# A change to a kernel

A Trainium2 kernel in raw Bass for eight cores. Each change is traced through the code before it is run; then its result is given, and at the end why.

## The inputs

The reference program's inputs, by name, type and shape, before any split over the cores:

~~~text
L0_attn_hidden_states: float32 [1, 2048, 256]
L0_attn_q_w: float32 [256, 256]
L0_attn_q_b: float32 [256]
L0_attn_k_w: float32 [256, 256]
L0_attn_k_b: float32 [256]
L0_attn_v_w: float32 [256, 256]
L0_attn_v_b: float32 [256]
L0_attn_o_w: float32 [256, 256]
L0_attn_o_b: float32 [256]
L0_ffn_w_gate: float32 [256, 1024]
L0_ffn_w_up: float32 [256, 1024]
L0_ffn_w_down: float32 [1024, 256]
L1_attn_Wq: float32 [256, 2048]
L1_attn_bq: float32 [2048]
L1_attn_Wk: float32 [256, 2048]
L1_attn_bk: float32 [2048]
L1_attn_Wv: float32 [256, 2048]
L1_attn_bv: float32 [2048]
L1_attn_Wo: float32 [2048, 256]
L1_attn_bo: float32 [256]
L1_ffn_Wg: float32 [16, 256]
L1_ffn_W1: float32 [16, 176, 256]
L1_ffn_W3: float32 [16, 176, 256]
L1_ffn_W2: float32 [16, 256, 176]
L1_ffn_Ws1: float32 [352, 256]
L1_ffn_Ws3: float32 [352, 256]
L1_ffn_Ws2: float32 [256, 352]
~~~

## The kernel

This version passes the check below. Parts that the changes do not touch are left out, as marked.

~~~python
import math
from contextlib import ExitStack
import concourse.bass as bass
from concourse import mybir
F32 = mybir.dt.float32
FR = mybir.dt.float32r
BF16 = mybir.dt.bfloat16
ALU = mybir.AluOpType
ACT = mybir.ActivationFunctionType
AX = mybir.AxisListType
CORES = 8
P = 128
T = 2048
D = 256
KT = D // P
NT = T // P
CH = 512
NCH = T // CH
TC = CH // P
INTER0 = 1024
NI0 = INTER0 // P
# ... lines 22 to 30 left out
NH = 16
HD = 128
R = NT
OWN = NT * R
SCALE = float(1.0 / (HD ** 0.5))
NEG = -1.0e30
HG = P // R
QP = 2
E = 16
G = 4
INTER1 = 176
SHARED = 352
ROWS = E * INTER1 + SHARED
# ... lines 44 to 49 stand in the diff
SBUF_START, SBUF_END = 16512, 229344
def addresses():
    at, a = {}, SBUF_START
    for name, kb in (("w0h", 32), ("w0l", 32), ("xTh", 16), ("xTl", 16), ("acc", 16), ("qkh", 32), ("qkl", 32), ("o32", 2), ("cst", 4),
                     ("stg", 12), ("resid", 2), ("ident", 0.5), ("xoh", 2), ("xol", 2), ("small", 0)):
        at[name] = a
        a += int(kb * 1024)
    a = at["qkh"]
# ... lines 58 to 62 left out
AT = addresses()
def build(nc, d, ctab, out):
    with ExitStack() as top:
        def sem(name):
            return top.enter_context(nc.semaphore(name))
# ... lines 68 to 74 stand in the diff
        m["causal"] = nc.alloc_sbuf_tensor_at("causal", [P, P], F32, offset=AT["o32"])
        layer0(nc, d, m, sem)
        attention_and_outputs(nc, d, m, ctab, out, sem)
def run_of(nc, at):
    def place(name, shape, dt):
        a = at[0]
        at[0] += -(-math.prod(shape[1:]) * (2 if dt == BF16 else 4) // 32) * 32
# ... lines 82 to 94 stand in the diff
    hsh, hsl, qp, ab, sg, cnt, win, ks, mnk, hh0, hh1, xn = [nc.alloc_sbuf_tensor_at(n, s, t, offset=AT[n]) for n, s, t in (
        ("hsh", [P, 4, CH], FR), ("hsl", [P, 4, CH], FR), ("qp", [P, KT, T], F32), ("ab", [P, 4, CH], F32), ("sg", [P, 2, CH], F32),
        ("cnt", [P, 4, CH], BF16), ("win", [P, 6, CH], BF16), ("ks", [P, TC, D], F32), ("mnk", [P, TC, D], F32),
        ("hh0", [P, 4, CH], F32), ("hh1", [P, 4, CH], F32), ("xn", [P, 2, TC, D], F32))]
    small = run_of(nc, [AT["small"]])
    ksum, bkv, bo, bd, hdb, mv, rstd, bst, nb, bqc, bq1, nbq, ones, eps, bq = [small(n, s, t) for n, s, t in (
        ("ksum", [P, TC // 2, D], F32), ("bkv", [P, 2 * D], F32), ("bo0", [P, D], F32), ("bd", [P, P], F32), ("hdb", [P, KT, P], FR),
        ("mv", [P, NT, 2], F32), ("rstd", [P, NT], F32), ("bst", [P, NT, 6], F32), ("nb1", [P, NT], F32), ("bqc", [P, KT], F32), ("bq1", [P, KT], F32),
        ("nbq", [P, KT], F32), ("ones", [P, L0_HEADS // KT], F32), ("eps", [P, 1], F32), ("bq", [P, QP], F32))]
    hh = (hh0, hh1)
# ... lines 105 to 115 left out
    zr = bkv
    mo32 = nc.alloc_sbuf_tensor_at("mo32", [P, KT, D], F32, offset=AT["w0h"] + OFF_Q * 4)
    zrs = [x[:, OFF_KV:OFF_KV + CH] for x in (wh, wl)]
    at32 = nc.alloc_sbuf_tensor_at("at32", [P, KT, CH], F32, offset=AT["w0h"] + (OFF_KV + CH) * 4)
# ... lines 120 to 126 stand in the diff
    GU_PIECE, DN_PIECE, LAST = 2, 6, len(PIECES)
    def key_columns(x):
        return x.rearrange("p (k c) -> p k c", k=KT)[:, :, 0:D]
    def piece(x, k):
        return key_columns(x[:, OFF_KV:OFF_O]) if k == 1 else x[:, PIECES[k][0]:PIECES[k][1]]
    def staged(k):
        s = stg[:, k % STAGES, :]
        return s[:, 0:KT * D].rearrange("p (k c) -> p k c", k=KT) if k == 1 else s[:, 0:PIECES[k][1] - PIECES[k][0]]
    x_in = [sem(f"a_x_in{n}") for n in range(NCH + 1)]
# ... lines 136 to 153 stand in the diff
    for n in range(1, NCH):
# ... lines 155 to 161 stand in the diff
        return slice(n * CH, (n + 1) * CH)
    def tiles(n):
        return slice(n * TC, (n + 1) * TC)
    def key_tiles(n, j):
        return ps[:, pair("k", n) + j, :].rearrange("p (t d) -> p t d", d=D)
    def token_tile(t):
        return (t // (NT // 2)) * 3 * QW + t % (NT // 2) * D
# ... lines 169 to 183 stand in the diff
        return g // 2 * 3 + g % 2 + 1
    with nc.Block() as block:
        @block.sync
        def _(sp):
            def x_load(a, b, k):
                sp.dma_start(acc[:, a:b, :], d["x"][a * P:b * P].rearrange("(t p) d -> p t d", p=P)).then_inc(x_in[k], 16)
            def w_load(k):
                if k >= STAGES:
                    sp.wait_ge(w_hi, k - STAGES + 1)
                    sp.wait_ge(w_lo, k - STAGES + 1)
                sp.dma_start(staged(k), piece(d["w0"], k)).then_inc(w_in[k % STAGES], 16)
            for k in range(2):
                x_load(k * TC // 2, (k + 1) * TC // 2, k)
# ... lines 197 to 204 stand in the diff
            w_load(2)
            sp.dma_start(bo[:], d["bo0"].partition_broadcast(P)).then_inc(c_in, 16)
            sp.dma_start(bd[:], d["bd"]).then_inc(c_in, 16)
            sp.dma_start(heads.rearrange("p k x -> p (k x)"), d["heads"]).then_inc(c_in, 16)
            sp.dma_start(bq[:], d["bq1"]).then_inc(c_in, 16)
            sp.dma_start(wv0, d["w0"][:, OFF_KV:OFF_O].rearrange("p (k c) -> p k c", k=KT)[:, :, D:2 * D]).then_inc(c_in, 16)
            sp.dma_start(wo0, d["w0"][:, OFF_O:OFF_GU].rearrange("p (k c) -> p k c", k=KT)).then_inc(c_in, 16)
            for k in range(3, LAST):
                w_load(k)
            def after_pieces(k):
                sp.wait_ge(w_hi, k + 1)
                sp.wait_ge(w_lo, k + 1)
            def key_weights(k):
                sp.dma_start(stg[:, WKST[k], :], d["wk"][:, k * STAGE:(k + 1) * STAGE]).then_inc(wk_in[k], 16)
            after_pieces(LAST - 2)
            sp.dma_start(wqst, d["wq"]).then_inc(wq_in, 16)
# ... lines 221 to 223 left out
            sp.wait_ge(wq_hi, 1)
            sp.wait_ge(wq_lo, 1)
            key_weights(2)
            sp.wait_ge(hd_rdy, 1)
            def own(n):
                sp.wait_ge(y_add, n + 1)
                for j in range(n * TC, (n + 1) * TC):
                    sp.dma_start(resid[(j % HG) * R:(j % HG + 1) * R, j // HG, :], acc[0:P:CORES, j, :]).then_inc(own_in[n], 16)
            for n in range(3):
                own(n)
# ... lines 234 to 241 stand in the diff
        @block.tensor
        def _(pe):
            def pair_free(kind, n):
                at = ring.index((kind, n)) - 3
                if at < 0:
                    return
                was, k = ring[at]
                if was == "turn":
                    pe.wait_ge(xl_rdy, (k + 1) * KT)
                elif was == "q":
                    pe.wait_ge(qf_rdy, (k + 1) * KT)
                elif was == "k":
                    pe.wait_ge(ks_rdy, (k + 1) * TC // 2)
                elif was == "gu":
                    pe.wait_ge(h_rdy, k + 1)
                elif was == "bc":
                    pe.wait_ge(at_rdy, k + 1)
# ... lines 259 to 265 stand in the diff
                pair_free("turn", n)
                for k in range(KT):
                    for j in range(TC):
                        pe.wait_ge(xn_rdy, n * TC + j + 1)
                        e = nc.tensor.transpose(ps[:, pair("turn", n) + k, j * P:(j + 1) * P], xns[n][:, j, k * P:(k + 1) * P], ident[:])
# ... lines 271 to 288 stand in the diff
                    pe.wait_ge(w_hi, 2)
                    pe.wait_ge(w_lo, 2)
                for j in range(TC):
                    i = 0
                    for k in range(KT):
                        for a, b in PARTS:
                            o, t = OFF_KV + k * 2 * D, n * CH + j * P
# ... lines 296 to 306 left out
            def key_sum():
                pe.wait_ge(ksum_rdy, 2 * NCH)
                pe.wait_ge(set_rdy, 1)
# ... lines 310 to 314 left out
            def values():
                pe.wait_ge(kx_rdy, 1)
                pe.wait_ge(c_in, 96)
                for h in range(KT):
                    for k in range(KT):
                        e = nc.tensor.matmul(ps[:, 0, h * D:(h + 1) * D], wv0[:, k, h * P:(h + 1) * P], kx[:, k, :], start=k == 0, stop=False,
                                             skip_group_check=True)
# ... lines 322 to 326 left out
            def denominators():
                pe.wait_ge(kz_rdy, 1 + KT)
                pe.wait_ge(qf_rdy, NCH * KT)
# ... lines 330 to 339 left out
            def gate_up(n, i):
                u = n * NI0 + i
                pair_free("gu", u)
                if n == 0:
                    pe.wait_ge(w_hi, GU_PIECE + i // 2 + 1)
                    pe.wait_ge(w_lo, GU_PIECE + i // 2 + 1)
# ... lines 346 to 353 left out
            def down(n, s):
# ... lines 355 to 358 left out
                        pe.wait_ge(mo_rdy, 1)
                        pe.wait_ge(zr_hi, 1)
                if n == 0:
# ... lines 362 to 376 stand in the diff
                pe.wait_ge(hd_rdy, 1)
                pe.wait_ge(zr_hi, 2)
                pe.wait_ge(zr_lo, 1)
                z = slice(n * ZB, (n + 1) * ZB)
                for k in range(KT):
                    for i in range(2):
                        e = nc.tensor.matmul(ps[:, pair("bc", n) + k, :], hdb[z, k, :], zrs[i][z, :], start=i == 0, stop=i == 1)
                e.then_inc(zb_ps, 1)
            def project(n):
# ... lines 386 to 391 left out
                e.then_inc(y_ps, 1)
            def second_turn(n):
                pair_free("turn2", n)
                for k in range(KT):
                    for j in range(TC):
                        pe.wait_ge(xn2_rdy, n * TC + j + 1)
                        e = nc.tensor.transpose(ps[:, pair("turn2", n) + k, j * P:(j + 1) * P], acc[:, n * TC + j, k * P:(k + 1) * P], ident[:])
                    e.then_inc(xT2_ps, 1)
            def own_queries(n):
                pair_free("lq", n)
# ... lines 402 to 428 stand in the diff
            queries(0)
            turn(1)
# ... lines 431 to 452 left out
            for n in range(1, NCH):
# ... lines 454 to 466 left out
                gate_up(n, 6)
                gate_up(n, 7)
# ... lines 469 to 476 stand in the diff
            key_fold(1)
            second_turn(3)
            key_fold(2)
# ... lines 480 to 486 stand in the diff
            def weights_hi(k):
                act.wait_ge(w_in[k % STAGES], 16 * (k // STAGES + 1))
                nc.scalar.activation(piece(wh, k), staged(k), ACT.Copy).then_inc(w_hi, 1)
            def root(k):
                r = rstd[:, ROOTS[k] * TC:ROOTS[k + 1] * TC]
                act.wait_ge(var_rdy, k + 1)
                nc.scalar.activation(r, r, ACT.Sqrt).then_inc(sqrt_rdy, 1)
            def input_hi(n):
                for k in range(KT):
                    act.wait_ge(xT_ps, n * KT + k + 1)
                    nc.scalar.activation(xTh[:, k, cols(n)], ps[:, pair("turn", n) + k, :], ACT.Copy).then_inc(xh_rdy, 1)
            def query_relu(n):
                if n == 0:
                    act.wait_ge(nbq_rdy, 2)
                for h in range(KT):
                    act.wait_ge(q_ps, n * KT + h + 1)
                    nc.scalar.activation(qp[:, h, cols(n)], ps[:, pair("q", n) + h, :], ACT.Relu, bias=nbq[:, h:h + 1], scale=-1.0).then_inc(minq_rdy, 1)
            def query_exp(n):
                act.wait_ge(minq_rdy, (n + 1) * KT)
                nc.scalar.activation(qp[:, :, cols(n)], qp[:, :, cols(n)], ACT.Exp, scale=-1.0).then_inc(expq_rdy, 1)
# ... lines 507 to 514 left out
            def silu(n, i):
# ... lines 516 to 519 left out
                nc.scalar.activation(sg[:, i % 2, :], ps[:, pair("gu", u), :], ACT.Silu).then_inc(sg_rdy, 1)
            def magnitude(n, i):
# ... lines 522 to 524 left out
                if u == 0:
                    act.wait_ge(kx_ps, 2)
                    act.wait_ge(ksum_rdy, 4)
                    act.wait_ge(kf_rdy, NCH)
                nc.scalar.activation(ab[:, i % 4, :], hh[i // 4][:, i % 4, :], ACT.Abs).then_inc(ab_rdy, 1)
            def kept_hi(g):
                if g:
                    act.wait_ge(y_ps, downs(g - 1))
                else:
                    act.wait_ge(mo_ps, 1)
                for k in range(4):
                    act.wait_ge(hm_rdy, g * 4 + k + 1)
                    nc.scalar.activation(hsh[:, k, :], hh[g % 2][:, k, :], ACT.Copy).then_inc(hs_hi, 1)
# ... lines 538 to 540 left out
            def second_norm(n):
                act.wait_ge(own_in[n], 16 * TC)
                act.wait_ge(rstd2_rdy, 2 * n + 2)
                for t in range(n * TC, (n + 1) * TC):
                    nc.scalar.activation(acc[:, t, :], acc[:, t, :], ACT.Identity, bias=nb[:, t:t + 1], scale=rstd[:, t:t + 1]).then_inc(xn2_rdy, 1)
            def second_input_hi(n):
# ... lines 547 to 571 stand in the diff
                    nc.scalar.activation(key_out(qkh, h), keyed(h), ACT.Copy).then_inc(qk_hi, 1)
            root(0)
# ... lines 574 to 600 left out
            act.wait_ge(c_in, 96)
            nc.scalar.activation(hdb[:], heads, ACT.Copy).then_inc(hd_rdy, 1)
# ... lines 603 to 606 left out
            act.wait_ge(kx_ps, NCH)
            nc.scalar.activation(kx.rearrange("p k d -> p (k d)"), ps[:, 0, :], ACT.Copy).then_inc(kx_rdy, 1)
            silu(0, 4)
            weights_hi(7)
            act.wait_ge(set_rdy, 2)
            act.wait_ge(z_ps, 2)
            nc.scalar.activation(zr[:], ps[:, 1, :], ACT.Identity, bias=eps[:, 0:1]).then_inc(zr_hi, 1)
# ... lines 614 to 616 left out
            nc.scalar.activation(mo32[:].rearrange("p k o -> p (k o)"), ps[:, 0, :], ACT.Copy).then_inc(mo_rdy, 1)
# ... lines 618 to 621 left out
            act.wait_ge(wq_in, 16)
            nc.scalar.activation(wqs[0], wqst, ACT.Copy).then_inc(wq_hi, 1)
# ... lines 624 to 626 left out
            nc.scalar.activation(zrs[0], zr[:], ACT.Copy).then_inc(zr_hi, 1)
            for n in range(1, NCH):
# ... lines 629 to 645 left out
                silu(n, 7)
                magnitude(n, 6)
# ... lines 648 to 669 stand in the diff
            def weights_lo(k):
                pool.wait_ge(w_hi, k + 1)
                pool.wait_ge(w_lo, k)
                nc.gpsimd.tensor_tensor(piece(wl, k), staged(k), piece(wh, k).bitcast(F32), ALU.subtract).then_inc(w_lo, 1)
            def key_sums(n):
                pool.wait_ge(kf_rdy, n + 1)
                half = [kss[n][:, a:a + TC // 2, :] for a in (0, TC // 2)]
                if n == 0:
                    nc.gpsimd.tensor_tensor(ksum[:], half[0], half[1], ALU.add).then_inc(ksum_rdy, 2)
                else:
                    for a in range(2):
                        pool.wait_ge(ksum_rdy, 2 * n + a)
                        nc.gpsimd.tensor_tensor(ksum[:], ksum[:], half[a], ALU.add).then_inc(ksum_rdy, 1)
            def output_bias(n):
# ... lines 684 to 693 stand in the diff
                pool.wait_ge(xn_hi, n + 1)
                nc.gpsimd.tensor_tensor(tokens(1, n), acc[:, tiles(n), :], tokens(0, n).bitcast(F32), ALU.subtract).then_inc(xn_lo, 1)
            nc.gpsimd.memset(ones[:], 1.0).then_inc(set_rdy, 1)
            nc.gpsimd.memset(eps[:], 1e-6).then_inc(set_rdy, 1)
# ... lines 698 to 709 left out
            nc.gpsimd.tensor_tensor(zrs[1], zr[:], zrs[0].bitcast(F32), ALU.subtract).then_inc(zr_lo, 1)
            pool.wait_ge(wq_hi, 1)
            nc.gpsimd.tensor_tensor(wqs[1], wqst, wqs[0].bitcast(F32), ALU.subtract).then_inc(wq_lo, 1)
# ... lines 713 to 728 stand in the diff
                for t in range(n * TC, (n + 1) * TC):
                    dve.wait_ge(x_in[t * 2 // TC if n == 0 else n + 1], 16)
                    nc.vector.bn_stats(bst[:, t, :], acc[:, t, :]).then_inc(st_rdy, 1)
                dve.wait_ge(st_rdy, (2 * n + 1) * TC)
                for t in range(n * TC, (n + 1) * TC):
                    nc.vector.bn_aggr(mv[:, t, :], bst[:, t, :]).then_inc(st_rdy, 1)
            def variance(k):
                a, b = ROOTS[k] * TC, ROOTS[k + 1] * TC
                dve.wait_ge(st_rdy, 2 * b)
                nc.vector.tensor_scalar(rstd[:, a:b], mv[:, a:b, 1], 1e-5, None, ALU.add).then_inc(var_rdy, 1)
            def scale(k):
                a, b = ROOTS[k] * TC, ROOTS[k + 1] * TC
                dve.wait_ge(sqrt_rdy, k + 1)
                nc.vector.reciprocal(rstd[:, a:b], rstd[:, a:b]).then_inc(rstd_rdy, 1)
                dve.wait_ge(rstd_rdy, k + 1)
            def norm(n):
                for t in range(n * TC, (n + 1) * TC):
                    nc.vector.tensor_scalar(xns[n][:, t % TC, :], acc[:, t, :], mv[:, t, 0:1], rstd[:, t:t + 1], ALU.subtract, ALU.mult).then_inc(xn_rdy, 1)
            def input_lo(n):
                for k in range(KT):
                    dve.wait_ge(xh_rdy, n * KT + k + 1)
                    nc.vector.tensor_tensor(xTl[:, k, cols(n)], ps[:, pair("turn", n) + k, :], xTh[:, k, cols(n)].bitcast(F32), ALU.subtract).then_inc(xl_rdy, 1)
            def query_features(n):
                dve.wait_ge(expq_rdy, n + 1)
                for h in range(KT):
# ... lines 754 to 759 stand in the diff
            def key_features(n):
                dve.wait_ge(expk_rdy, n + 1)
                nc.vector.scalar_tensor_tensor(kss[n], kss[n], 1.0, mnks[n % 2], ALU.add, ALU.max).then_inc(kf_rdy, 1)
            def weights_lo(k):
                dve.wait_ge(w_hi, k + 1)
                dve.wait_ge(w_lo, k)
                nc.vector.tensor_tensor(piece(wl, k), staged(k), piece(wh, k).bitcast(F32), ALU.subtract).then_inc(w_lo, 1)
            def member(n, i):
                u = n * NI0 + i
                dve.wait_ge(sg_rdy, u + 1)
                dve.wait_ge(gu_ps, u + 1)
                if i % 4 == 0 and u >= NI0:
                    dve.wait_ge(hs_hi, u - 4)
                    dve.wait_ge(hs_lo, u - 4)
# ... lines 774 to 780 left out
                nc.vector.tensor_tensor(hh[i // 4][:, i % 4, :], sg[:, i % 2, :], ps[:, pair("gu", u) + 1, :], ALU.mult).then_inc(h_rdy, 1)
            def compare(g):
                dve.wait_ge(ab_rdy, g * 4 + 4)
                for a, c, o in ((0, 3, 0), (1, 2, 3), (2, 1, 5)):
                    nc.vector.tensor_tensor(win[:, o:o + c, :], ab[:, a:a + 1, :].broadcast_to([P, c, CH]), ab[:, a + 1:4, :], ALU.is_ge).then_inc(win_rdy, 1)
            def count(g):
# ... lines 787 to 791 left out
                nc.vector.tensor_tensor(cnt[:, 0:2, :], win[:, 1:4:2, :], win[:, 2:5:2, :], ALU.add).then_inc(cnt_rdy, 1)
                nc.vector.tensor_tensor(cnt[:, 2:4, :], win[:, 1:3, :], win[:, 3:5, :], ALU.add).then_inc(cnt_rdy, 1)
                dve.wait_ge(cnt_rdy, g * 4 + 2)
                nc.vector.tensor_tensor(cnt[:, 0:4:3, :], cnt[:, 0:4:3, :], win[:, 0:6:5, :], ALU.add).then_inc(cnt_rdy, 1)
                nc.vector.tensor_tensor(cnt[:, 1:3, :], cnt[:, 1:3, :], win[:, 0:6:5, :], ALU.subtract).then_inc(cnt_rdy, 1)
# ... lines 797 to 801 left out
            def kept_lo(g):
                for k in range(4):
                    dve.wait_ge(hs_hi, g * 4 + k + 1)
                    nc.vector.tensor_tensor(hsl[:, k, :], hh[g % 2][:, k, :], hsh[:, k, :].bitcast(F32), ALU.subtract).then_inc(hs_lo, 1)
            def second_add(n):
                dve.wait_ge(y_ps, 3 * n + 3)
                dve.wait_ge(bo_add, n + 1)
                a = acc[:, tiles(n), :].rearrange("p a b -> p (a b)")
                nc.vector.tensor_tensor(a, a, ps[:, 0:2, :].rearrange("p a b -> p (a b)"), ALU.add).then_inc(y_add, 1)
            def second_statistics(n):
# ... lines 812 to 818 left out
                nc.vector.tensor_scalar(rstd[:, tiles(n)], mv[:, tiles(n), 1], 1e-5, None, ALU.add).then_inc(var2_rdy, 1)
# ... lines 820 to 825 left out
            def second_input_lo(n):
                for k in range(KT):
                    dve.wait_ge(xT2_hi, n * KT + k + 1)
                    nc.vector.tensor_tensor(xTl[:, k, cols(n)], ps[:, pair("turn2", n) + k, :], xTh[:, k, cols(n)].bitcast(F32), ALU.subtract).then_inc(xT2_lo, 1)
            def divide(n):
                dve.wait_ge(zb_ps, n + 1)
                if n:
                    dve.wait_ge(y_ps, 3 * n)
                else:
# ... lines 835 to 847 stand in the diff
                    nc.vector.tensor_tensor(key_out(qkl, h), keyed(h), key_out(qkh, h).bitcast(F32), ALU.subtract).then_inc(qk_lo, 1)
            def within_heads():
                dve.wait_ge(c_in, 96)
# ... lines 851 to 861 left out
            variance(0)
            scale(0)
# ... lines 864 to 870 stand in the diff
            variance(1)
            scale(1)
# ... lines 873 to 917 left out
            for n in range(1, NCH):
# ... lines 919 to 938 left out
                member(n, 7)
                compare(2 * n + 1)
# ... lines 941 to 959 stand in the diff
        "xTh", "xTl", "wh", "wl", "qkh", "qkl", "xoh", "xol", "resid", "ident", "ps")]
    HJ = NT // 2 - 1
    steps = [[(HJ, 0), (HJ, 1)]]
    for g in range(2):
        for j in range(HJ):
            pair = [(j, g), (2 * HJ - j, g)]
            steps.append(pair if j % TC == 0 else pair[::-1])
        steps.append([(NT - 1, g)])
# ... lines 968 to 982 left out
    NW = 4
    WC = NH * D // NW
    HW = NH // NW
# ... lines 986 to 991 left out
    HSLOTS = 4
# ... lines 993 to 1009 left out
    xT, w, qk, pt = (xTh, xTl), (wh, wl), (qkh, qkl), (pth, ptl)
    (c_bf, s_ps, mx_rdy, nb_rdy, ex_rdy, sum_rdy, ri_rdy, pT_ps, pt_hi, pt_lo, pv_ps, o_rdy, oT_ps, oT_hi, oT_lo) = [sem("t_" + s) for s in (
# ... lines 1012 to 1018 left out
    wgh = small("wgh", [P, KT, E], FR)
    wgl = small("wgl", [P, KT, E], FR)
    cb = small("cb", [P, MT, E + 1], F32)
    tie = small("tie", [P, E, E], F32)
    lg, ex, sc, mk, rk = [small(n, [P, MT, E], F32) for n in ("lg", "ex", "sc", "mk", "rk")]
    m1 = small("m1", [P, MT], F32)
# ... lines 1025 to 1031 stand in the diff
    y = free[:, STAGED * UW + 2 * OWN:STAGED * UW + 2 * OWN + MT * D]
    e0, e1 = [cst[:, x:x + 2, :].rearrange("p s (a b) -> p s a b", b=E) for x in (0, 2)]
    wv = [[(w[:, 2 * QW:3 * QW] if h < NH // 2 else w[:, QW:2 * QW]).rearrange("p (h x) -> p h x", h=NH // 2)[:, h % (NH // 2), :] for h in range(NH)]
          for w in (wh, wl)]
    wo = [[w[:, q:q + QW].rearrange("p (h x) -> p h x", h=NH // 2)[:, h % (NH // 2), :] for h in range(NH) for q in (h // (NH // 2) * 3 * QW,)]
          for w in (wh, wl)]
    starts = [q * QW + k * UW for q in (2, 1, 0, 3) for k in range(2)]
    ring = [[w[:, o:o + UW] for o in starts] for w in (wh, wl)]
    oT, o, xo, hp = (qkh, qkl), (oh, ol), (xoh, xol), (hh, hl)
    w_in = [sem(f"o_w_in{k}") for k in range(2 * STAGED)]
    cw_in = [sem(f"o_cw_in{k}") for k in range(CSLOTS)]
    (perm_in, yt_rdy, b_in, xo_rdy, w_hi, w_lo, wg_hi, wg_lo, lg_ps, mx_set, rex_rdy, r_v, cb_rdy, cT_set, cT_ps, cT_rdy, ct_out,
     v_ps, o_hi, o_lo, wo_ps, u_ps, sg_rdy, h_rdy, hc_rdy, h_hi, h_lo, dn_ps, bo_add, y_rdy, stored) = [sem("o_" + s) for s in (
# ... lines 1045 to 1075 left out
    def flat(a, b):
        return ps[:, 0:TC, :].rearrange("p a b -> p (a b)")[:, a:b]
    def exps(i, end):
        return cumx[i] + sum(a < end for _, a, _ in PIECES[i])
    def turned(c):
        return 4 + c % 2
# ... lines 1082 to 1088 stand in the diff
            sp.dma_start(wg[:], d["wg"]).then_inc(b_in, 16)
            sp.dma_start(bv[:], d["bv1"]).then_inc(b_in, 16)
            sp.dma_start(bo1[:], d["bo1"].partition_broadcast(P)).then_inc(b_in, 16)
            sp.dma_start(perm[:], d["perm"]).then_inc(perm_in, 16)
            sp.dma_start(tie[:].rearrange("p a b -> p (a b)"), d["tie"].partition_broadcast(P)).then_inc(b_in, 16)
            def weights_in(k):
                earlier = [x for x in range(k) if slot(x) == slot(k)]
                if earlier:
                    sp.wait_ge(w_hi, earlier[-1] + 1)
                    sp.wait_ge(w_lo, earlier[-1] + 1)
# ... lines 1099 to 1103 left out
            def combine_in(u):
                if u >= CSLOTS:
                    sp.wait_ge(hc_rdy, u - CSLOTS + 1)
                for e, a, b in owners(u):
                    sp.dma_start(cst[a:b, u % CSLOTS, :], ctab[e].partition_broadcast(b - a)).then_inc(cw_in[u % CSLOTS], 16)
# ... lines 1109 to 1127 left out
        def _(pe):
            def scores(i, c):
                if i:
                    pe.wait_ge(ex_rdy, exps(i - 1, (c // 2 + 1) * PAIR))
                for u, j, g, at in STEP_SECS[i]:
                    a, b = max(at * P, c * CH), min((at + j + 1) * P, (c + 1) * CH)
                    if a >= b:
                        continue
                    tok, w = a - at * P, max(b - a, 2 * P)
                    ends = b == (at + j + 1) * P
# ... lines 1138 to 1145 stand in the diff
                            pe.wait_ge(c_bf, 2)
                        e = nc.tensor.matmul(flat(b - P, b), idb[:], czb[:], start=False, stop=True, skip_group_check=True)
                if c % 2:
                    e.then_inc(s_ps, 1)
            def turn(i, c):
                pe.wait_ge(ex_rdy, exps(i, (c + 1) * CH))
# ... lines 1152 to 1194 left out
            def head(h):
                if h % HW == 0:
                    pe.wait_ge(w_hi, h // HW + 1)
                    pe.wait_ge(w_lo, h // HW + 1)
                if h >= NH // 2:
                    pe.wait_ge(oT_hi, count)
                    pe.wait_ge(oT_lo, count)
                if h >= HBANKS:
                    pe.wait_ge(o_lo, h - HBANKS + 1)
                i = 0
# ... lines 1205 to 1211 stand in the diff
                pe.wait_ge(o_hi, h + 1)
                pe.wait_ge(o_lo, h + 1)
                if h % HW == 0:
                    pe.wait_ge(w_hi, NW + h // HW + 1)
                    pe.wait_ge(w_lo, NW + h // HW + 1)
                for t in range(MT):
                    for i, (a, b) in enumerate(PARTS):
# ... lines 1219 to 1227 left out
            def up(u):
                pe.wait_ge(w_hi, 2 * NW + u + 1)
                pe.wait_ge(w_lo, 2 * NW + u + 1)
# ... lines 1231 to 1249 left out
            pe.wait_ge(m["qk_hi"], NH)
            pe.wait_ge(m["qk_lo"], NH)
# ... lines 1252 to 1292 left out
        def _(act):
# ... lines 1294 to 1300 left out
            def hi(i, c):
# ... lines 1302 to 1304 left out
                nc.scalar.activation(pth[:, c * TC:(c + 1) * TC, :], ps[:, turned(c), :].rearrange("p (t x) -> p t x", x=P),
                                     ACT.Copy).then_inc(pt_hi, 1)
            def out_normed(u):
# ... lines 1308 to 1311 left out
                nc.scalar.activation(o32[:, u % 2, :], ps[:, 6 + u % 2, 0:D], ACT.Copy, scale=ri[:, u:u + 1]).then_inc(o_rdy, 1)
            def out_hi(u, j, g):
                act.wait_ge(oT_ps, u + 1)
                nc.scalar.activation(place(qkh, j, g), ps[:, 6 + u % 2, D:2 * D].rearrange("p (k x) -> p k x", k=KT), ACT.Copy).then_inc(oT_hi, 1)
            def weights_hi(k):
# ... lines 1317 to 1320 left out
                elif 0 <= u < 4:
                    act.wait_ge(v_ps, NH // 2 if u < 2 else NH)
# ... lines 1323 to 1326 left out
                nc.scalar.activation(split_at(k)[0], staged(k), ACT.Copy).then_inc(w_hi, 1)
            def head_hi(h):
                act.wait_ge(v_ps, h + 1)
                nc.scalar.activation(oh[:, h, :], ps[:, head_bank(h), 0:OWN], ACT.Identity, bias=bv[:, h:h + 1]).then_inc(o_hi, 1)
            def silu(u):
# ... lines 1332 to 1334 left out
                nc.scalar.activation(sg[:, u % 2, :], ps[:, bank(u), 0:OWN], ACT.Silu).then_inc(sg_rdy, 1)
            def hidden_hi(u):
                act.wait_ge(hc_rdy, u + 1)
                if u >= HSLOTS:
                    act.wait_ge(dn_ps, u - HSLOTS + 1)
                nc.scalar.activation(hh[:, u % HSLOTS, :], weighted(u), ACT.Copy).then_inc(h_hi, 1)
            act.wait_ge(m["causal_in"], 16)
            nc.scalar.activation(czb[:], m["causal"][:], ACT.Copy).then_inc(c_bf, 1)
            nc.scalar.activation(idb[:], ident[:], ACT.Copy).then_inc(c_bf, 1)
            for x in range(len(PIECES[0])):
                exp(0, x)
            for i in range(N):
                if i == 0:
                    act.wait_ge(b_in, 64)
                    nc.scalar.activation(wgh[:], wg[:], ACT.Copy).then_inc(wg_hi, 1)
# ... lines 1350 to 1352 left out
                if i == TABLE:
                    act.wait_ge(cT_ps, 1)
                    nc.scalar.activation(cT[:], ps[:, CT, 0:OWN], ACT.Copy).then_inc(cT_rdy, 1)
# ... lines 1356 to 1385 left out
            for t in range(MT):
                act.wait_ge(wo_ps, t + 1)
                nc.scalar.activation(o32[:, t, :], ps[:, Y + t, 0:D], ACT.Copy).then_inc(yt_rdy, 1)
# ... lines 1389 to 1412 left out
        def _(dve):
# ... lines 1414 to 1417 left out
            def bias(i, q):
# ... lines 1419 to 1639 left out
~~~

## The check

Each version is built for the chip and then run in the instruction-level simulator with its race detector on. The run must end, and the outputs must be finite and agree with the reference within bounds. A version can fail by a data race, a semaphore race, a deadlock, NaN or inf, wrong values, a read of memory that it has not written, or a refusal by the build. The simulator fills memory that was never written with NaN and refuses most reads of bytes that still belong to an earlier tile.

## Change 1, to the kernel above

~~~diff
--- before.py
+++ after.py
@@ -44,6 +44,7 @@
 NI1 = -(-ROWS // P)
 UW = 3 * D
 PARTS = ((0, 0), (0, 1), (1, 0))
+LATE = ((0, 0), (1, 0), (0, 1))
 STAGES = 3
 STAGE = 1024
 QW = W0_COLS // 4
@@ -68,7 +69,7 @@
         m = {"ps": top.enter_context(nc.psum_tensor("ps", [P, 8, CH], F32))}
         m["wh"], m["wl"], m["xTh"], m["xTl"], m["acc"] = [nc.alloc_sbuf_tensor_at(n, s, t, offset=AT[n]) for n, s, t in (
             ("w0h", [P, W0_COLS], FR), ("w0l", [P, W0_COLS], FR), ("xTh", [P, KT, T], FR), ("xTl", [P, KT, T], FR), ("acc", [P, NT, D], F32))]
-        m["qkh"], m["qkl"] = [nc.alloc_sbuf_tensor_at(n, [P, KT, NT, 2 * P], FR, offset=AT[n]) for n in ("qkh", "qkl")]
+        m["qkh"], m["qkl"] = [nc.alloc_sbuf_tensor_at(n, [P, 2, KT, NT, P], FR, offset=AT[n]) for n in ("qkh", "qkl")]
         m["stg"], m["resid"], m["ident"] = [nc.alloc_sbuf_tensor_at(n, s, F32, offset=AT[n]) for n, s in (
             ("stg", [P, STAGES, STAGE]), ("resid", [P, OWN // P, D]), ("ident", [P, P]))]
         m["xoh"], m["xol"] = [nc.alloc_sbuf_tensor_at(n, [P, KT, OWN], FR, offset=AT[n]) for n in ("xoh", "xol")]
@@ -82,13 +83,17 @@
         assert at[0] <= SBUF_END
         return nc.alloc_sbuf_tensor_at(name, shape, dt, offset=a)
     return place
+def half_of(h):
+    return 1 - h // HG
 def first_scores(nc, m):
-    n = 0
-    for k in range(KT):
-        for a, b in PARTS:
-            qk, x = (m["qkh"], m["qkl"])[a], (m["xTh"], m["xTl"])[b]
-            nc.tensor.matmul(m["ps"][:, 0, :], qk[:, k, NT // 2 - 1, 0:P], x[:, k, 0:CH], start=n == 0, stop=n == KT * len(PARTS) - 1)
-            n += 1
+    for c in range(2):
+        n = 0
+        for k in range(KT):
+            for a, b in PARTS:
+                qk, x = (m["qkh"], m["qkl"])[a], (m["xTh"], m["xTl"])[b]
+                nc.tensor.matmul(m["ps"][:, c, :], qk[:, half_of(0), k, NT // 2 - 1, :], x[:, k, c * CH:(c + 1) * CH],
+                                 start=n == 0, stop=n == KT * len(PARTS) - 1 and c == 0, skip_group_check=True)
+                n += 1
 def layer0(nc, d, m, sem):
     acc, resid, wh, wl, ident, ps, stg, xTh, xTl, qkh, qkl = [m[k] for k in (
         "acc", "resid", "wh", "wl", "ident", "ps", "stg", "xTh", "xTl", "qkh", "qkl")]
@@ -120,7 +125,7 @@
     wqst, wqs = stg[:, 0, 0:KT * QP * P], [m[x][:].rearrange("p k x -> p (k x)") for x in ("xoh", "xol")]
     ROOTS = (0, 1, 2, NCH)
     WKST = (1, 2, 0, 1)
-    WK = (QW + 3 * STAGE, 3 * QW, 3 * QW + STAGE, QW + 3 * STAGE)
+    lq32 = nc.alloc_sbuf_tensor_at("lq32", [P, 3, STAGE], F32, offset=AT["w0h"] + QW * 4)
     w, x, hs, qk = (wh, wl), (xTh, xTl), (hsh, hsl), (qkh, qkl)
     HW = NH // 4
     PIECES = [(OFF_Q, OFF_KV), None] + [(o, o + STAGE) for o in range(OFF_GU, W0_COLS, STAGE)]
@@ -136,18 +141,18 @@
     w_in = [sem(f"a_w_in{k}") for k in range(STAGES)]
     wk_in = [sem(f"a_wk_in{k}") for k in range(4)]
     own_in = [sem(f"a_own_in{n}") for n in range(NCH)]
-    (id_in, b_in, c_in, wq_in, causal_in, st_rdy, var_rdy, sqrt_rdy, rstd_rdy, w_hi, w_lo, wq_hi, wq_lo, wk_hi, wk_lo, set_rdy, hd_rdy, xn_rdy, bo_add,
+    (id_in, b_in, bk_in, c_in, wq_in, causal_in, st_rdy, var_rdy, sqrt_rdy, rstd_rdy, w_hi, w_lo, wq_hi, wq_lo, set_rdy, hd_rdy, xn_rdy, bo_add,
      xT_ps, xh_rdy, xl_rdy, q_ps, nbq_rdy, minq_rdy, expq_rdy, qf_rdy, k_ps, ks_rdy, mink_rdy, expk_rdy, kf_rdy, ksum_rdy,
      kx_ps, kx_rdy, z_ps, kz_rdy, kvT_ps, kvm_rdy, z_rdy, zr_hi, zr_lo, mo_ps, mo_rdy,
      g_ps, gu_ps, sg_rdy, h_rdy, ab_rdy, win_rdy, cnt_rdy, hm_rdy, hs_hi, hs_lo, y_ps, y_add, zb_ps, at_rdy,
      st2_rdy, var2_rdy, sqrt2_rdy, rstd2_rdy, xn2_rdy, xT2_ps, xT2_hi, xT2_lo, xn_hi, xn_lo,
-     lq_ps, lq_hi, lq_lo, qk_ps, qk_hi, qk_lo) = [sem("a_" + s) for s in (
-         "id_in b_in c_in wq_in causal_in st_rdy var_rdy sqrt_rdy rstd_rdy w_hi w_lo wq_hi wq_lo wk_hi wk_lo set_rdy hd_rdy xn_rdy bo_add "
+     lq_ps, lq_rdy, qk_ps, qk_hi, qk_lo) = [sem("a_" + s) for s in (
+         "id_in b_in bk_in c_in wq_in causal_in st_rdy var_rdy sqrt_rdy rstd_rdy w_hi w_lo wq_hi wq_lo set_rdy hd_rdy xn_rdy bo_add "
          "xT_ps xh_rdy xl_rdy q_ps nbq_rdy minq_rdy expq_rdy qf_rdy k_ps ks_rdy mink_rdy expk_rdy kf_rdy ksum_rdy "
          "kx_ps kx_rdy z_ps kz_rdy kvT_ps kvm_rdy z_rdy zr_hi zr_lo mo_ps mo_rdy "
          "g_ps gu_ps sg_rdy h_rdy ab_rdy win_rdy cnt_rdy hm_rdy hs_hi hs_lo y_ps y_add zb_ps at_rdy "
          "st2_rdy var2_rdy sqrt2_rdy rstd2_rdy xn2_rdy xT2_ps xT2_hi xT2_lo xn_hi xn_lo "
-         "lq_ps lq_hi lq_lo qk_ps qk_hi qk_lo").split()]
+         "lq_ps lq_rdy qk_ps qk_hi qk_lo").split()]
     m["qk_hi"], m["qk_lo"], m["causal_in"] = qk_hi, qk_lo, causal_in
     ring = [("turn", 0), ("q", 0), ("turn", 1), ("k", 0), ("q", 1), ("gu", 0), ("turn", 2), ("k", 1), ("q", 2), ("gu", 1), ("turn", 3), ("k", 2), ("q", 3),
             ("gu", 2), ("k", 3), ("gu", 3), ("gu", 4), ("gu", 5), ("gu", 6), ("gu", 7)]
@@ -155,7 +160,7 @@
         u = n * NI0
         ring += [("gu", u), ("gu", u + 1)] + ([("turn2", n - 2)] if n >= 2 else [("bc", 0)])
         ring += [("gu", u + 2), ("gu", u + 3), ("gu", u + 4), ("bc", n), ("gu", u + 5), ("gu", u + 6), ("gu", u + 7)]
-    ring += [("lq", 0), ("lq", 1), ("turn2", 2), ("qk", 0), ("qk", 2), ("lq", 2), ("qk", 4), ("qk", 6), ("turn2", 3), ("qk", 8), ("qk", 10), ("lq", 3), ("qk", 12), ("qk", 14)]
+    ring += [("lq", 0), ("lq", 1), ("qk", 0), ("qk", 2), ("turn2", 2), ("lq", 2), ("qk", 4), ("qk", 6), ("turn2", 3), ("qk", 8), ("qk", 10), ("lq", 3), ("qk", 12), ("qk", 14)]
     def pair(kind, n):
         return 2 + 2 * (ring.index((kind, n)) % 3)
     def cols(n):
@@ -169,15 +174,12 @@
     def tokens(part, n):
         a = token_tile(n * TC)
         return w[part][:, a:a + TC * D].rearrange("p (t d) -> p t d", d=D)
-    def query_slot(n):
-        return QW + n % 3 * STAGE
-    def query_out(part, n, p):
-        a = query_slot(n)
-        return w[part][:, a:a + STAGE].rearrange("p (x r) -> p x r", r=QP)[:, :, p]
+    def query_out(n, p):
+        return lq32[:, n % 3, :].rearrange("p (x r) -> p x r", r=QP)[:, :, p]
     def key_bank(h):
         return pair("qk", h // 2 * 2) + h % 2
     def key_out(a, h):
-        return a[:, :, :, h * R:(h + 1) * R]
+        return a[:, half_of(h), :, :, h % HG * R:(h % HG + 1) * R]
     def keyed(h):
         return ps[:, key_bank(h), :].rearrange("p (k j r) -> p k j r", k=KT, r=R)
     def downs(g):
@@ -197,8 +199,8 @@
             sp.dma_start(ident[:], d["ident"]).then_inc(id_in, 16)
             w_load(0)
             sp.dma_start(bqc[:], d["bq0"]).then_inc(b_in, 16)
-            sp.dma_start(bkv[:], d["bkv0"].partition_broadcast(P)).then_inc(b_in, 16)
             x_load(TC, 2 * TC, 2)
+            sp.dma_start(bkv[:], d["bkv0"].partition_broadcast(P)).then_inc(bk_in, 16)
             w_load(1)
             for n in range(2, NCH):
                 x_load(n * TC, (n + 1) * TC, n + 1)
@@ -234,8 +236,7 @@
             sp.wait_ge(cnt_rdy, 2 * NCH * 4)
             sp.dma_start(m["causal"][:], d["causal"]).then_inc(causal_in, 16)
             own(3)
-            sp.wait_ge(wk_hi, 1)
-            sp.wait_ge(wk_lo, 1)
+            sp.wait_ge(qk_ps, HW)
             key_weights(3)
             for n in range(NCH):
                 sp.wait_ge(own_in[n], 16 * TC)
@@ -259,7 +260,7 @@
                 elif was == "turn2":
                     pe.wait_ge(xT2_lo, (k + 1) * KT)
                 elif was == "lq":
-                    pe.wait_ge(lq_lo, (k + 1) * QP)
+                    pe.wait_ge(lq_rdy, (k + 1) * QP)
                 else:
                     pe.wait_ge(qk_lo, k + 2)
             def turn(n):
@@ -271,18 +272,22 @@
                     e.then_inc(xT_ps, 1)
             def queries(n):
                 pair_free("q", n)
-                if n == 0:
-                    pe.wait_ge(w_hi, 1)
-                    pe.wait_ge(w_lo, 1)
-                for h in range(KT):
-                    i = 0
-                    for k in range(KT):
-                        pe.wait_ge(xl_rdy, n * KT + k + 1)
-                        for a, b in PARTS:
+                for a, b in LATE:
+                    if n == 0 and (a, b) == (0, 0):
+                        pe.wait_ge(w_hi, 1)
+                    if n == 0 and (a, b) == (1, 0):
+                        pe.wait_ge(w_lo, 1)
+                    for h in range(KT):
+                        for k in range(KT):
+                            if (a, b) == (0, 0):
+                                pe.wait_ge(xh_rdy, n * KT + k + 1)
+                            if (a, b) == (0, 1):
+                                pe.wait_ge(xl_rdy, n * KT + k + 1)
                             o = OFF_Q + k * D + h * P
-                            e = nc.tensor.matmul(ps[:, pair("q", n) + h, :], w[a][:, o:o + P], x[b][:, k, cols(n)], start=i == 0, stop=i == 5)
-                            i += 1
-                    e.then_inc(q_ps, 1)
+                            e = nc.tensor.matmul(ps[:, pair("q", n) + h, :], w[a][:, o:o + P], x[b][:, k, cols(n)],
+                                                 start=(a, b, k) == (0, 0, 0), stop=(a, b, k) == (0, 1, KT - 1), skip_group_check=True)
+                        if (a, b) == (0, 1):
+                            e.then_inc(q_ps, 1)
             def keys(n):
                 pair_free("k", n)
                 if n == 0:
@@ -362,15 +367,14 @@
                     pe.wait_ge(w_hi, DN_PIECE + s + 1)
                     pe.wait_ge(w_lo, DN_PIECE + s + 1)
                 pe.wait_ge(hs_hi, n * NI0 + 4 * s + 4)
-                pe.wait_ge(hs_lo, n * NI0 + 4 * s + 4)
-                for t in range(TC):
-                    c = 0
+                for a, b in PARTS:
                     for j in range(4):
-                        for a, b in PARTS:
+                        if a == 1:
+                            pe.wait_ge(hs_lo, n * NI0 + 4 * s + j + 1)
+                        for t in range(TC):
                             o = OFF_DN + (s * 4 + j) * D
                             e = nc.tensor.matmul(ps[:, t // 2, (t % 2) * D:(t % 2 + 1) * D], hs[a][:, j, t * P:(t + 1) * P], w[b][:, o:o + D],
-                                                 start=s == 0 and t % 2 == 0 and c == 0, stop=False, skip_group_check=True)
-                            c += 1
+                                                 start=(s, t % 2, a, b, j) == (0, 0, 0, 0, 0), stop=False, skip_group_check=True)
                 e.then_inc(y_ps, 1)
             def broadcast(n):
                 pair_free("bc", n)
@@ -402,27 +406,26 @@
                 pe.wait_ge(wq_hi, 1)
                 pe.wait_ge(wq_lo, 1)
                 pe.wait_ge(xT2_hi, (n + 1) * KT)
-                pe.wait_ge(xT2_lo, (n + 1) * KT)
-                for p in range(QP):
-                    i = 0
-                    for k in range(KT):
-                        for a, b in PARTS:
+                for a, b in LATE:
+                    if (a, b) == (0, 1):
+                        pe.wait_ge(xT2_lo, (n + 1) * KT)
+                    for p in range(QP):
+                        for k in range(KT):
                             o = (k * QP + p) * P
-                            e = nc.tensor.matmul(ps[:, pair("lq", n) + p, :], wqs[a][:, o:o + P], x[b][:, k, cols(n)], start=i == 0, stop=i == 5)
-                            i += 1
-                    e.then_inc(lq_ps, 1)
+                            e = nc.tensor.matmul(ps[:, pair("lq", n) + p, :], wqs[a][:, o:o + P], x[b][:, k, cols(n)],
+                                                 start=(a, b, k) == (0, 0, 0), stop=(a, b, k) == (0, 1, KT - 1), skip_group_check=True)
+                        if (a, b) == (0, 1):
+                            e.then_inc(lq_ps, 1)
             def key_fold(n):
-                pe.wait_ge(wk_hi, n + 1)
-                pe.wait_ge(wk_lo, n + 1)
-                pe.wait_ge(lq_hi, (n + 1) * QP)
-                pe.wait_ge(lq_lo, (n + 1) * QP)
+                pe.wait_ge(wk_in[n], 16)
+                pe.wait_ge(lq_rdy, (n + 1) * QP)
                 for h in range(n * HW, (n + 1) * HW):
                     if h % 2 == 0:
                         pair_free("qk", h)
+                    o, c = h % HW * D, h % HW * OWN
                     for k in range(KT):
-                        for i, (a, b) in enumerate(PARTS):
-                            o, c = WK[n] + (h % HW) * D + k * P, query_slot(n) + (h % HW) * OWN
-                            e = nc.tensor.matmul(ps[:, key_bank(h), k * D:(k + 1) * D], w[a][:, o:o + P], w[b][:, c:c + OWN], start=i == 0, stop=i == 2)
+                        e = nc.tensor.matmul(ps[:, key_bank(h), k * D:(k + 1) * D], stg[:, WKST[n], o + k * P:o + (k + 1) * P],
+                                             lq32[:, n % 3, c:c + OWN], start=True, stop=True)
                     e.then_inc(qk_ps, 1)
             pe.wait_ge(id_in, 16)
             turn(0)
@@ -469,8 +472,8 @@
                 down(n, 0)
             own_queries(0)
             own_queries(1)
+            key_fold(0)
             second_turn(2)
-            key_fold(0)
             down(3, 1)
             project(3)
             own_queries(2)
@@ -480,7 +483,9 @@
             own_queries(3)
             key_fold(3)
             pe.wait_ge(y_add, NCH)
+            pe.wait_ge(qk_hi, NH // 2)
             pe.wait_ge(qk_lo, NH // 2)
+            pe.wait_ge(xT2_lo, 2 * KT)
             first_scores(nc, m)
         @block.scalar
         def _(act):
@@ -547,25 +552,18 @@
                 for k in range(KT):
                     act.wait_ge(xT2_ps, n * KT + k + 1)
                     nc.scalar.activation(xTh[:, k, cols(n)], ps[:, pair("turn2", n) + k, :], ACT.Copy).then_inc(xT2_hi, 1)
-            def own_query_hi(n):
+            def own_query(n):
                 if n == 0:
                     act.wait_ge(c_in, 96)
                 if n == 3:
                     act.wait_ge(qk_ps, HW)
                 for p in range(QP):
                     act.wait_ge(lq_ps, n * QP + p + 1)
-                    nc.scalar.activation(query_out(0, n, p), ps[:, pair("lq", n) + p, :], ACT.Identity, bias=bq[:, p:p + 1]).then_inc(lq_hi, 1)
-            def key_weights_hi(k):
-                act.wait_ge(wk_in[k], 16)
-                if k == 0:
-                    act.wait_ge(gu_ps, NCH * NI0)
-                elif k < 3:
-                    act.wait_ge(y_ps, downs(2 * NCH - 1))
-                else:
-                    act.wait_ge(qk_ps, HW)
-                nc.scalar.activation(wh[:, WK[k]:WK[k] + STAGE], stg[:, WKST[k], :], ACT.Copy).then_inc(wk_hi, 1)
+                    nc.scalar.activation(query_out(n, p), ps[:, pair("lq", n) + p, :], ACT.Identity, bias=bq[:, p:p + 1]).then_inc(lq_rdy, 1)
             def key_fold_hi(n):
                 if n == 0:
+                    act.wait_ge(hs_lo, NCH * NI0)
+                if n == 2:
                     act.wait_ge(y_ps, downs(2 * NCH - 1))
                 for h in range(n * HW, (n + 1) * HW):
                     act.wait_ge(qk_ps, h + 1)
@@ -648,22 +646,18 @@
                 magnitude(n, 7)
                 second_root(n - 1)
                 second_norm(n - 1)
-            key_weights_hi(0)
-            own_query_hi(0)
-            own_query_hi(1)
+            own_query(0)
+            own_query(1)
             kept_hi(2 * NCH - 1)
             second_input_hi(2)
             key_fold_hi(0)
-            key_weights_hi(1)
-            key_weights_hi(2)
-            own_query_hi(2)
             second_root(3)
+            own_query(2)
             second_norm(3)
             key_fold_hi(1)
-            key_weights_hi(3)
             second_input_hi(3)
             key_fold_hi(2)
-            own_query_hi(3)
+            own_query(3)
             key_fold_hi(3)
         @block.gpsimd
         def _(pool):
@@ -684,10 +678,6 @@
                 pool.wait_ge(c_in, 96)
                 pool.wait_ge(xn_rdy, (n + 1) * TC)
                 nc.gpsimd.tensor_tensor(acc[:, tiles(n), :], acc[:, tiles(n), :], bo[:].unsqueeze(1).broadcast_to([P, TC, D]), ALU.add).then_inc(bo_add, 1)
-            def key_weights_lo(k):
-                pool.wait_ge(wk_hi, k + 1)
-                a = WK[k]
-                nc.gpsimd.tensor_tensor(wl[:, a:a + STAGE], stg[:, WKST[k], :], wh[:, a:a + STAGE].bitcast(F32), ALU.subtract).then_inc(wk_lo, 1)
             def normed(n):
                 pool.wait_ge(xn2_rdy, (n + 1) * TC)
                 nc.gpsimd.tensor_copy(tokens(0, n), acc[:, tiles(n), :]).then_inc(xn_hi, 1)
@@ -713,16 +703,9 @@
             for n in range(1, NCH):
                 if n == 2:
                     output_bias(3)
-            key_weights_lo(0)
-            key_weights_lo(1)
-            key_weights_lo(2)
             pool.wait_ge(y_ps, 3 * NCH)
-            normed(0)
-            key_weights_lo(3)
-            normed(1)
-            pool.wait_ge(qk_ps, 3 * HW)
-            normed(2)
-            normed(3)
+            for n in range(NCH):
+                normed(n)
         @block.vector
         def _(dve):
             def statistics(n):
@@ -754,6 +737,8 @@
                     q = qp[:, h, cols(n)]
                     nc.vector.scalar_tensor_tensor(q, ps[:, pair("q", n) + h, :], bq1[:, h:h + 1], q, ALU.add, ALU.max).then_inc(qf_rdy, 1)
             def key_bias(n):
+                if n == 0:
+                    dve.wait_ge(bk_in, 16)
                 for j in range(TC // 2):
                     dve.wait_ge(k_ps, n * TC // 2 + j + 1)
                     nc.vector.tensor_tensor(kss[n][:, 2 * j:2 * j + 2, :], key_tiles(n, j), bkv[:, 0:D].unsqueeze(1).broadcast_to([P, 2, D]), ALU.add).then_inc(ks_rdy, 1)
@@ -835,13 +820,6 @@
                     dve.wait_ge(mo_ps, 1)
                 b = pair("bc", n)
                 nc.vector.tensor_tensor(at32[:], qp[:, :, cols(n)], ps[:, b:b + KT, :], ALU.mult).then_inc(at_rdy, 1)
-            def own_query_lo(n):
-                if n == 0:
-                    dve.wait_ge(c_in, 96)
-                for p in range(QP):
-                    dve.wait_ge(lq_hi, n * QP + p + 1)
-                    nc.vector.scalar_tensor_tensor(query_out(1, n, p), ps[:, pair("lq", n) + p, :], bq[:, p:p + 1], query_out(0, n, p).bitcast(F32),
-                                                   ALU.add, ALU.subtract).then_inc(lq_lo, 1)
             def key_fold_lo(n):
                 for h in range(n * HW, (n + 1) * HW):
                     dve.wait_ge(qk_hi, h + 1)
@@ -864,7 +842,7 @@
             norm(0)
             weights_lo(0)
             input_lo(0)
-            dve.wait_ge(b_in, 32)
+            dve.wait_ge(b_in, 16)
             nc.vector.tensor_scalar(nbq[:], bqc[:], -1.0, None, ALU.mult).then_inc(nbq_rdy, 1)
             nc.vector.tensor_scalar(bq1[:], bqc[:], 1.0, None, ALU.add).then_inc(nbq_rdy, 1)
             statistics(1)
@@ -941,19 +919,15 @@
                 second_scale(n - 1)
                 count(2 * n + 1)
             keep(2 * NCH - 1)
-            own_query_lo(0)
-            own_query_lo(1)
             kept_lo(2 * NCH - 1)
             second_input_lo(2)
             key_fold_lo(0)
             second_add(3)
             second_statistics(3)
             second_scale(3)
-            own_query_lo(2)
             key_fold_lo(1)
             second_input_lo(3)
             key_fold_lo(2)
-            own_query_lo(3)
             key_fold_lo(3)
 def attention_and_outputs(nc, d, m, ctab, out, sem):
     xTh, xTl, wh, wl, qkh, qkl, xoh, xol, resid, ident, ps = [m[k] for k in (
@@ -1025,7 +999,7 @@
     gm, keep = [small(n, [P, MT, G], F32) for n in ("gm", "keep")]
     c0, c1 = [small(n, [P, MT, G, G], F32) for n in ("c0", "c1")]
     oh, ol = [x[:].rearrange("p a b -> p (a b)").rearrange("p (h x) -> p h x", h=NH) for x in (xTh, xTl)]
-    hh, hl = [x[:, 0, 0:HSLOTS, :] for x in (qkh, qkl)]
+    hh, hl = [x[:, 0, 0, 0:2 * HSLOTS, :].rearrange("p (s t) x -> p s (t x)", s=HSLOTS) for x in (qkh, qkl)]
     free = qp[:].rearrange("p k t -> p (k t)")
     more = free[:, 0:STAGED * UW].rearrange("p (s c) -> p s c", s=STAGED)
     sg = free[:, STAGED * UW:STAGED * UW + 2 * OWN].rearrange("p (s x) -> p s x", s=2)
@@ -1082,7 +1056,7 @@
     def token_tile(t):
         return (t // (NT // 2)) * 3 * QW + t % (NT // 2) * D
     def place(x, j, g):
-        return x[:, :, j, g * P:(g + 1) * P]
+        return x[:, 1 - g, :, j, :]
     with nc.Block() as block:
         @block.sync
         def _(sp):
@@ -1138,8 +1112,9 @@
                     n = 0
                     for k in range(KT):
                         for x, y in PARTS:
-                            e = nc.tensor.matmul(flat(a, a + w), place(qk[x], j, g)[:, k, :], xT[y][:, k, tok:tok + w],
-                                                 start=n == 0, stop=n == 5 and not ends, skip_group_check=True)
+                            if (i, c) != (0, 1):
+                                e = nc.tensor.matmul(flat(a, a + w), place(qk[x], j, g)[:, k, :], xT[y][:, k, tok:tok + w],
+                                                     start=n == 0, stop=n == 5 and not ends, skip_group_check=True)
                             n += 1
                     if ends:
                         if i == 0:
@@ -1205,7 +1180,7 @@
                 for k in range(KT):
                     for a, b in PARTS:
                         e = nc.tensor.matmul(ps[:, head_bank(h), 0:OWN], wv[a][h][:, k * HD:(k + 1) * HD],
-                                             oT[b][:, k, :, h * R:(h + 1) * R], start=i == 0, stop=i == 5)
+                                             oT[b][:, half_of(h), k, :, h % HG * R:(h % HG + 1) * R], start=i == 0, stop=i == 5)
                         i += 1
                 e.then_inc(v_ps, 1)
             def output_weights(h):
~~~

### Trace

1. The diff, hunk by hunk.
- `LATE` is added: hi·hi, lo·hi, hi·lo.
- `qkh`/`qkl` become `[P, 2, KT, NT, P]`. `half_of(h)` is new.
- `first_scores` now fills PSUM banks 0 and 1.
- `WK` goes; `lq32` `[P, 3, STAGE]` F32 is placed at `w0h + QW*4`.
- Semaphores: `bk_in` and `lq_rdy` come; `wk_hi`, `wk_lo`, `lq_hi`, `lq_lo` go.
- Ring tail: `qk 0`, `qk 2` move before `turn2 2`.
- `query_out`, `key_out`, the `bkv` load and the wait before `key_weights(3)` change.
- PE: `queries`, `down`, `own_queries`, `key_fold`, the issue order, and the waits before `first_scores`.
- ACT, Pool and DVE: the key splits and the query lo part go; `key_fold_hi` waits and order change; `normed` loses a wait.
- Second layer: `place`, `hh`/`hl`, `scores`, and the `oT` operand.

2. Layout of `qkh`. Size is 2·2·16·128 = 8192 words, 32 KiB, the same as 2·16·256. `key_out` gives `[P, KT, NT, R]`, matching `keyed` "p k j r". Head 0 goes to half 1, columns 0..15; head 7 to half 1, 112..127; head 8 to half 0, 0..15; head 15 to half 0, 112..127. `place` uses `1 - g`, so g=0 is half 1: agreement. The `oT` operand is 16 tiles of 16 columns = 256 = `OWN`. `hh` takes 8 tiles of 128, rearranged to four slots of 256, so four slots of `OWN` remain. The indices agree.

3. Does `lq32` overwrite anything live? `w0h` is 32 KiB = 8192 words, so `QW` = 2048, and `lq32` covers columns 2048..5119. `PIECES` puts gate/up weights at 2048..6143 (pieces 2 to 5) and down weights at 6144..8191 (pieces 6, 7). The removed `key_weights_hi(0)` held `act.wait_ge(gu_ps, NCH * NI0)`, which used to shield this area. The new `own_query(0)` first waits `lq_ps` ≥ 1, incremented by a PE matmul issued after the last `gate_up`. The Trainium skill states that matmuls start and complete in program order, so every gate/up read has ended. `mo32`, `zrs` and `at32` lie below column 2048. Closed.

4. Who writes `lq32` and `stg` before the fold reads them? `key_fold(n)` waits `wk_in[n]` ≥ 16 and `lq_rdy` ≥ 2(n+1). Each `own_query` makes two increments, all on ACT. Slots are 0, 1, 2, 0. The refill by `own_query(3)` waits `qk_ps` ≥ 4, which is fold 0 finished. `stg` slots are 1, 2, 0, 1; load 3 waits the same `qk_ps` ≥ 4. Both operands are F32 in SBUF, 128 columns stationary and 256 moving. One matmul per k with `start=True, stop=True` writes 256 columns; the second k's start clears bits in the bank, not the first half's data, and nothing accumulates onto that half. Legal and ordered.

5. PSUM ring. The tail is gu29, gu30, gu31, lq0, lq1, qk0, qk2, turn2 2, lq2, qk4, qk6, turn2 3, qk8, qk10, lq3, qk12, qk14. Waits three back: lq0 on `h_rdy` 30; qk0 on 32; qk2 on `lq_rdy` 2; turn2 2 on `lq_rdy` 4; lq2 on `qk_lo` 2; qk4 on `qk_lo` 4; qk6 on `xT2_lo` 6; turn2 3 on `lq_rdy` 6; qk8 on `qk_lo` 6; lq3 on `xT2_lo` 8; qk14 on `qk_lo` 12. PE issues in this order. With the lo split gone, ACT alone reads an lq bank, so `lq_rdy` is the full release.

6. Can these waits form a cycle? PE after fold 0: `second_turn(2)`, `down(3, 1)`, `project(3)`. ACT: `own_query(0)`, `own_query(1)`, `kept_hi(7)`, `second_input_hi(2)`, `key_fold_hi(0)`. `kept_hi(7)` needs `y_ps` ≥ downs(6) = 10, from `down(3, 0)`, issued earlier. `key_fold_hi(0)` needs `hs_lo` 32, from DVE `kept_lo(7)`, which needs only `hs_hi`. DVE then does `second_input_lo(2)`, `key_fold_lo(0)`, `second_add(3)`; the last needs `project(3)`, which PE reaches without fold 0's evacuation. ACT `second_root(3)` follows that sum. `own_query(2)` needs `own_queries(2)`, which needs `qk_lo` 2 and `xT2_lo` 6, both earlier on DVE. SP `own(3)` waits `y_add` 4 and then `qk_ps` 4, already met. The later trips, folds 2 and 3, go the same way. No cycle appears.

7. Does fold 0 write over `hsh`/`hsl` while `down(3, 1)` reads them? `key_fold_hi` now waits for `downs(7)` only at n=2. Heads 0..7 touch only half 1, bytes 16384..32767 of each of `qkh` and `qkl`; heads 8..15 touch half 0 after `y_ps` ≥ 11. Whether `hsh` and `hsl` lie in half 0 is decided by the `AT` lines left out, so no fault can be shown here. Other users: `hh` is finished at `hs_lo` 32, and `qp` by `divide(3)`, because gu31's `pair_free` waited `at_rdy` 4 before any `qk_ps`.

8. `queries` and `own_queries` in `LATE` order. The two groups interleave but h (or p) selects a different bank, so one start does not clear the other's bits. Start is at (0,0,k=0), stop at (0,1,k=1), and the increment comes per bank on that last pass. `xTh` is waited for in the first pass, `w_lo` before the second, `xTl` before the third. In `own_queries` both `wqs` waits precede everything. Sums have the same six terms.

9. `down`. At s=0, a=b=0, j=0: t=0 starts bank 0; t=1 has no start, finds its columns clear and overwrites; t=2 starts bank 1; t=3 overwrites. Later j accumulate. This is the permitted form the Trainium skill gives: a start only on the first matmul issued in the bank. `hsl` is read only for a=1, after `hs_lo` ≥ 8n+4s+j+1. `kept_hi` of the next group waits `y_ps`, which follows all four `hs_lo`.

10. `first_scores`. c=0 stops; c=1 leaves its group open. Step 0's first section is tile 7, g=0, keys 0..1023, so c=1 is a=512, w=512, tok=512: exactly the precomputed block, from half 1. `scores(0, 1)` skips those six and still issues the mask matmul, start False, stop True, so `e` exists for `s_ps`. Banks 0 and 1 are free at `y_add` 4; `qk_hi`/`qk_lo` ≥ 8 cover heads 0..7; `xT2_lo` ≥ 4 covers columns 0..1023.

11. `normed`. Tokens occupy columns 0..2047 and 6144..8191, disjoint from `lq32`. The removed `qk_ps` wait guarded split key weights that no longer exist there. `y_ps` ≥ 12 ends reads of `mo32`, `zrs`, `at32` and the down weights.

12. `bkv`. `b_in` now has one DMA and DVE waits 16; `bk_in` has one DMA, and `key_bias(0)` waits 16 before its first read. Later DVE readers follow it. No shared count is left ambiguous.

13. Weighing. No printed line shows a fault. The riskiest new access is `key_fold_hi(0)` writing `qkh` before the last down; heads 0..7 going to half 1, with `if n == 2: act.wait_ge(y_ps, downs(2 * NCH - 1))` before half 0, closes it as far as printed lines reach. The residual risk is the unprinted placement of `hsh` and `hsl`. The forecast is a pass.

Verdict before the run: it passes the check (chance of passing: 82 in 100).

### Result

The version passed the check.

## Why change 1 passed

A near version deadlocked:

~~~text
DeadlockException: Deadlock detected!
simulate(): machine quiescent with 45 timeline(s) still parked — deadlock:
  core 0 I-1555: parked on SemWait { wait: SyncWait { sync_type: semaphore, id: 177, ant_name: Some("a_xn2_rdy"), wait_mode: sem_ge_imm, wait_value: Some(13), wait_reg: None }, receive_overhead_ns: 29 }
  core 0 I-2050: parked on SemWait { wait: SyncWait { sync_type: semaphore, id: 176, ant_name: Some("a_rstd2_rdy"), wait_mode: sem_ge_imm, wait_value: Some(8), wait_reg: None }, receive_overhead_ns: 8 }
[cut]
~~~

From that version to this one:

~~~diff
--- before.py
+++ after.py
@@ -925,6 +925,6 @@
             second_add(3)
             second_statistics(3)
+            second_scale(3)
             key_fold_lo(1)
-            second_scale(3)
             second_input_lo(3)
             key_fold_lo(2)
~~~

The order that the near version breaks is that between ACT and DVE around fold 1. ACT runs `second_root(3)`, `own_query(2)`, `second_norm(3)`, then `key_fold_hi(1)`. `second_norm(3)` waits for `own_in[3]` and then at `act.wait_ge(rstd2_rdy, 2 * n + 2)`, which is 8. The body of `second_scale` is left out, but the repair moves only its call, which bears out that it raises `rstd2_rdy`. DVE must therefore run `second_scale(3)` before anything that needs `key_fold_hi(1)`. The passing version does so: `second_scale(3)` stands before `key_fold_lo(1)`, whose first wait is `qk_hi` 5.

The near version swaps those two lines. DVE then waits in `key_fold_lo(1)` for `qk_hi` 5, ACT produces that only after `second_norm(3)`, and `second_norm(3)` needs the `second_scale(3)` standing behind DVE's wait. The message prints I-2050 parked on `a_rstd2_rdy` at 8. It also prints I-1555 on `a_xn2_rdy` at 13, which is `second_turn(3)` with 3·4+0+1, a consequence. The parked DVE instruction lies in the cut part, so its place in `key_fold_lo(1)` is likely.

The deciding rule comes from the code: each engine meets its blocking waits in program order. The Trainium skill supports it for ACT and DVE, whose queues are strict FIFO.

The trace in hindsight. The forecast was right. Step 6 decided it, since it looked for a cycle and found none. On ACT its walk went from `second_root(3)` to `own_query(2)` and stopped there, however, and it closed the rest with "The later trips, folds 2 and 3, go the same way." It did not trace `second_norm(3)` waiting for `second_scale(3)`, the dependency on which the near version deadlocked. Step 13 named the fold's write over `hsh` and `hsl` as the riskiest place instead. Step 7 rested on the left-out `AT` lines, and step 10 relied on the left-out section table. The result settles both for the simulated run: no race and no wrong value was reported. It settles nothing about the chip.

To carry over. When work is removed or reordered on two in-order engines, write both orders side by side and check that each producer, here `second_scale(3)`, stands before any wait that depends on what the other engine does after consuming it.
